# Reordering of the TensorE attention loop: score lead, value matmuls and running-max scores

A Trainium2 kernel in raw Bass, reviewed for correctness before it was run.

## The reference

~~~python
import numpy as np
import jax
import jax.numpy as jnp
def _softmax(x, axis=-1):
    return jax.nn.softmax(x, axis=axis)
def _gelu(x):
    return jax.nn.gelu(x, approximate=True)
def _silu(x):
    return jax.nn.silu(x)
def _sigmoid(x):
    return jax.nn.sigmoid(x)
def _layernorm(x, axis=-1, eps=1e-05):
    m = jnp.mean(x, axis=axis, keepdims=True)
    v = jnp.var(x, axis=axis, keepdims=True)
    return (x - m) / jnp.sqrt(v + eps)
def _scatter_add(tgt, idx, src, axis=0):
    return tgt.at[idx].add(src)
def _segment_sum(src, seg, n):
    return jax.ops.segment_sum(src, seg, n)
kernel_name = 'mk_recurrent_d1_jaxref_r4_ee35cf'
def setup_inputs(seed: int=0):
    np.random.seed(seed)
    _w = jnp.asarray
    def _L0_attn_setup():
        import jax, jax.numpy as jnp
        import numpy as np
        N_HEADS = 16
        ROPE_BASE = 10000.0
        def _rope(x):
            B, L, H, Dh = x.shape
            half = Dh // 2
            inv_freq = 1.0 / ROPE_BASE ** (jnp.arange(0, half, dtype=jnp.float32) / half)
            ang = jnp.arange(L, dtype=jnp.float32)[:, None] * inv_freq[None, :]
            cos = jnp.concatenate([jnp.cos(ang), jnp.cos(ang)], axis=-1).astype(x.dtype)
            sin = jnp.concatenate([jnp.sin(ang), jnp.sin(ang)], axis=-1).astype(x.dtype)
            cos = cos[None, :, None, :]
            sin = sin[None, :, None, :]
            x1, x2 = (x[..., :half], x[..., half:])
            rot = jnp.concatenate([-x2, x1], axis=-1)
            return x * cos + rot * sin
        key = jax.random.key(seed)
        k1, k2, k3 = jax.random.split(key, 3)
        B, L, D = (2, 512, 256)
        x = jax.random.normal(k1, (B, L, D), dtype=jnp.float32)
        w_qkv = jax.random.normal(k2, (3 * D, D), dtype=jnp.float32) * D ** (-0.5)
        w_out = jax.random.normal(k3, (D, D), dtype=jnp.float32) * D ** (-0.5)
        return {'x': x, 'w_qkv': w_qkv, 'w_out': w_out}
    _L0_attn_in = _L0_attn_setup()
    def _L0_ffn_setup():
        import jax, jax.numpy as jnp
        import numpy as np
        B, S, H, E, D = (4, 1024, 256, 8, 64)
        key = jax.random.key(seed)
        k0, k1, k2, k3, k4 = jax.random.split(key, 5)
        scale_h = 1.0 / np.sqrt(H)
        scale_d = 1.0 / np.sqrt(D)
        return {'x': jax.random.normal(k0, (B, S, H), dtype=jnp.float32), 'gate_w': jax.random.normal(k1, (E, H), dtype=jnp.float32) * scale_h, 'wg': jax.random.normal(k2, (E, H, D), dtype=jnp.float32) * scale_h, 'wu': jax.random.normal(k3, (E, H, D), dtype=jnp.float32) * scale_h, 'wd': jax.random.normal(k4, (E, D, H), dtype=jnp.float32) * scale_d}
    _L0_ffn_in = _L0_ffn_setup()
    _d = {'L0_attn_x': _L0_attn_in['x'], 'L0_attn_w_qkv': _L0_attn_in['w_qkv'], 'L0_attn_w_out': _L0_attn_in['w_out'], 'L0_ffn_gate_w': _L0_ffn_in['gate_w'], 'L0_ffn_wg': _L0_ffn_in['wg'], 'L0_ffn_wu': _L0_ffn_in['wu'], 'L0_ffn_wd': _L0_ffn_in['wd']}
    _x0 = _d['L0_attn_x']
    _d['L0_attn_x'] = jax.random.normal(jax.random.fold_in(jax.random.key(seed), 1), (2, 2048, 256), dtype=_x0.dtype)
    del _x0
    return _d
def reference(L0_attn_x, L0_attn_w_qkv, L0_attn_w_out, L0_ffn_gate_w, L0_ffn_wg, L0_ffn_wu, L0_ffn_wd):
    def _L0_attn_ref(x, w_qkv, w_out):
        import jax, jax.numpy as jnp
        import numpy as np
        N_HEADS = 16
        ROPE_BASE = 10000.0
        def _rope(x):
            B, L, H, Dh = x.shape
            half = Dh // 2
            inv_freq = 1.0 / ROPE_BASE ** (jnp.arange(0, half, dtype=jnp.float32) / half)
            ang = jnp.arange(L, dtype=jnp.float32)[:, None] * inv_freq[None, :]
            cos = jnp.concatenate([jnp.cos(ang), jnp.cos(ang)], axis=-1).astype(x.dtype)
            sin = jnp.concatenate([jnp.sin(ang), jnp.sin(ang)], axis=-1).astype(x.dtype)
            cos = cos[None, :, None, :]
            sin = sin[None, :, None, :]
            x1, x2 = (x[..., :half], x[..., half:])
            rot = jnp.concatenate([-x2, x1], axis=-1)
            return x * cos + rot * sin
        B, L, D = x.shape
        H = N_HEADS
        Dh = D // H
        qkv = jnp.einsum('bld,ed->ble', x, w_qkv)
        q, k, v = jnp.split(qkv, 3, axis=-1)
        q = q.reshape(B, L, H, Dh)
        k = k.reshape(B, L, H, Dh)
        v = v.reshape(B, L, H, Dh)
        q = _rope(q)
        k = _rope(k)
        scale = 1.0 / jnp.sqrt(jnp.asarray(Dh, dtype=x.dtype))
        scores = jnp.einsum('blhd,bmhd->bhlm', q, k) * scale
        attn = jax.nn.softmax(scores, axis=-1)
        out = jnp.einsum('bhlm,bmhd->blhd', attn, v).reshape(B, L, D)
        return jnp.einsum('bld,ed->ble', out, w_out)
    def _L0_ffn_ref(x, gate_w, wg, wu, wd):
        import jax, jax.numpy as jnp
        import numpy as np
        B, S, H, E, D = (4, 1024, 256, 8, 64)
        b, s, h = x.shape
        xf = x.reshape(-1, h)
        logits = jnp.einsum('th,eh->te', xf, gate_w)
        expert_idx = jnp.argmax(logits, axis=-1)
        onehot = jax.nn.one_hot(expert_idx, gate_w.shape[0], dtype=x.dtype)
        g = jnp.einsum('th,ehd->etd', xf, wg)
        u = jnp.einsum('th,ehd->etd', xf, wu)
        inter = jnp.square(jax.nn.relu(g)) * u
        inter = inter * onehot.T[:, :, None]
        out = jnp.einsum('etd,edh->th', inter, wd)
        return out.reshape(b, s, h)
    x = L0_attn_x
    xn = _layernorm(x, axis=-1)
    s = _L0_attn_ref(xn, L0_attn_w_qkv, L0_attn_w_out)
    g = _silu(_L0_ffn_ref(xn, L0_ffn_gate_w, L0_ffn_wg, L0_ffn_wu, L0_ffn_wd))
    x = x + s * g
    return x
_drawn_inputs = setup_inputs
def setup_inputs(seed=0):
    import zlib
    import numpy as np
    out = dict(_drawn_inputs(seed))
    spreads = {}
    factors = {}
    for name, (base, spread) in spreads.items():
        noise = np.random.default_rng([zlib.crc32(name.encode()), seed]).standard_normal(out[name].shape)
        drawn = base * np.exp(spread * noise) if base else spread * noise
        out[name] = jnp.asarray(drawn.astype(out[name].dtype))
    for name, factor in factors.items():
        out[name] = (out[name] * factor).astype(out[name].dtype)
    return out
~~~

## The kernel before

This version passed the check below.

Parts that the change does not touch are left out, as marked.

~~~python
import concourse.bass as bass
from concourse import mybir
from contextlib import ExitStack
def layer_kernel(nc, x_in, w_in, wout_in, wg_in, wu_in, wd_in, rope_in, ident_in, rank_in, out):
    F32, BF16, F32R = mybir.dt.float32, mybir.dt.bfloat16, mybir.dt.float32r
    ALU, ACT, AX = mybir.AluOpType, mybir.ActivationFunctionType, mybir.AxisListType
    B, L, D = 2, 2048, 256
    H, DH = 16, 16
    E, DE = 8, 64
    P = 128
    NT = B * L // P
    GT = 4
    NG = NT // GT
    W = GT * P
    KC = D // P
    KB = L // P
    XCUT = (0, GT, 2 * GT, 4 * GT, NT)
    LAG = 2
    HB = KB // 2
    UNITS = {t: ((t - HB - 4, 0),) for t in range(HB + 4, 2 * HB + 4)}
    late = [(q, 1) for q in range(HB)] + [(q, u) for q in range(HB, KB) for u in range(2)]
    UNITS.update({NT + LAG - 12 + i: tuple(late[2 * i:2 * i + 2]) for i in range(12)})
    NU = 2 * KB
    NF = NT + E - 1
    ZR = 3
    FG = 3
    XR = 3
    SC = 14
    FB = 2
    QK = 2 * D
    VG = D + E
    NPART = 2
    KR = 3 * DH
    KS = KR + NPART
    ABASE = 64
    HM = 2 * KC
    NM = NPART * HM
    NH = B * H
    QT = L // W
    SCALE = DH ** -0.5
    EPS = 1e-5
    NC = B * KC
    NR = 4
    CP = NH // 2 // NC
    LOADS = 6
    CUTS = 4
    NBB = 3
    PVB = 3
    AB = 4
    AHEAD = KB + 5
# ... lines 51 to 53 left out
    with ctx:
        def sb(name, shape, dt=F32):
            return ctx.enter_context(nc.sbuf_tensor(name, shape, dt))
        def sem(name):
            return ctx.enter_context(nc.semaphore(name))
        parts_d = nc.dram_tensor("parts_d", (NPART, 2, B * D, L), F32, kind="Internal").ap()
        onum_d = nc.dram_tensor("onum_d", (B * D, L), F32, kind="Internal").ap()
        orec_d = nc.dram_tensor("orec_d", (NH, L), F32, kind="Internal").ap()
        xs_d = nc.dram_tensor("xs_d", (NF * P, D), F32, kind="Internal").ap()
        ys_d = nc.dram_tensor("ys_d", (NF * P, D), F32, kind="Internal").ap()
# ... lines 64 to 77 left out
        ARENA = 18800
# ... lines 79 to 103 left out
        GROUPS_END = at[0]
# ... lines 105 to 107 left out
        HEADS_AT = at[0]
# ... lines 109 to 157 left out
        ps = ctx.enter_context(nc.psum_tensor("ps", [P, 8, 512], F32))
# ... lines 159 to 213 left out
        mrow_ready = sem("mrow_ready")
        shift_loaded = [sem(f"shift_loaded{i}") for i in range(2)]
        loaded = [sem(f"loaded{i}") for i in range(2)]
        scored = [sem(f"scored{i}") for i in range(NBB)]
        exp_done = [sem(f"exp_done{i}") for i in range(NBB)]
# ... lines 219 to 231 left out
        PSTORES = 16 * NPART * 2
        NW = 2
        NP = NH // 2
        BUSES = [[len(range((i - s) % NBB, KB * QT, NBB)) for i in range(NBB)] for s in range(2)]
        PAIR_BUSES = [BUSES[0][i] + BUSES[1][i] for i in range(NBB)]
        NB2 = KB // 2
        ENDT = KB // 2
        SETUP_STEPS = 7 * (len(XCUT) - 1)
# ... lines 240 to 243 left out
        def b_bank(s, kb, c):
            return (kb * QT + c + s) % NBB
        def b_before(pi, s, kb, c):
            bank = b_bank(s, kb, c)
            return pi * PAIR_BUSES[bank] + (s * BUSES[0][bank] + (kb * QT + c) // NBB)
        block = ctx.enter_context(nc.Block())
        def stack_loads(eng, head, qstack, kstack, base, done, cols=slice(0, L)):
# ... lines 251 to 256 left out
        def _(sp):
# ... lines 258 to 264 left out
            for p in range(NT // 2):
# ... lines 266 to 280 left out
                if p == NT // 4 - 1:
                    for i in range(2):
                        sp.wait_ge(parts_stored[i], PSTORES * NT // 8)
                    stack_loads(sp, 0, qs[0], ks[0], ABASE, a_loaded[0], slice(L // 2, L))
                    stack_loads(sp, 0, qs[0], ks[0], 0, loaded[0], slice(L // 2, L))
                if p == NT // 4 + 1:
                    stack_loads(sp, 1, qs[1], ks[1], ABASE, a_loaded[1])
                if p == NT // 4 + 2:
                    stack_loads(sp, 1, qs[1], ks[1], 0, loaded[1])
            def load_a(head, s):
                stack_loads(sp, head, qs[s], ks[s], ABASE, a_loaded[s])
            def load(head, s):
                stack_loads(sp, head, qs[s], ks[s], 0, loaded[s])
            def shift(head, s):
                sp.wait_ge(mrow_ready, head + 1)
                for q in range(4):
                    sp.dma_start(qs[s][KR:KS, :].rearrange("a (t q i) -> a t q i", q=4, i=32)[:, :, q, :],
                                 mrow[32 * q:32 * (q + 1), :]).then_inc(shift_loaded[s], 16)
            def store_sums(head, s, pi):
                sp.wait_ge(o_out[s], past(pi + 1))
                sp.wait_ge(rec_stored[s], past(pi * 16))
                sp.dma_start(spread[s], osb[s][0:P:32, :]).then_inc(spread_in[s], 16)
                for c in range(QT):
                    sp.dma_start(onum_d[bass.ds(head * DH, DH), c * W:(c + 1) * W],
                                 osb[s][32 * c + 1:32 * c + 1 + DH, :]).then_inc(o_stored[s], 16)
# ... lines 306 to 309 left out
            def load_chunk(m, p0, p1):
# ... lines 311 to 314 left out
                for s in range(2):
                    sp.wait_ge(o_stored[s], past(16 * QT * (m * CP + p1)))
                sp.dma_start(onum[rows, m, :], onum_d[m * P + rows.start:m * P + rows.stop, :]).then_inc(chunk_loaded, 16)
                for s in range(2):
# ... lines 319 to 352 left out
            def pair(pi, between=None):
                for s in range(2):
# ... lines 355 to 358 left out
                    if not known or n + 3 < NH:
                        sp.wait_ge(a_scored[1], n * KB + KB)
                        load_a(n + 3, 1 - s)
                    if between and s:
                        between()
                    store_sums(n, s, pi)
                    if not known or n + 2 < NH:
                        sp.wait_ge(scored[b_bank(s, KB - 1, QT - 1)], b_before(pi, s, KB - 1, QT - 1) + 1)
                        load(n + 2, s)
                    store_inverse(n, s, pi)
# ... lines 369 to 386 left out
        def _(act):
# ... lines 388 to 421 left out
            def high_part(t):
                p, half = divmod(t, 2)
                act.wait_ge(pt_done, t + 1)
                if p >= 2 and half == 0:
                    act.wait_ge(parts_stored[p % 2], p // 2 * PSTORES)
                nc.scalar.copy(pst[p % 2][:, 0:HM, half * P:(half + 1) * P].bitcast(F32R),
# ... lines 428 to 434 left out
            for t in range(NT):
                n, j = divmod(t, GT)
                qkv_copy(t)
                if j < 2 and n + 1 < NG:
                    xt_copy(n + 1, j)
                if t >= LAG:
# ... lines 441 to 455 left out
            def experts():
                turned_out(0)
                for i in range(NF + 2):
# ... lines 459 to 465 left out
                    if i >= 2:
                        act.wait_ge(y_done, i - 1)
                        g, z = divmod(i - 2, FG)
                        if g >= XR and z == 0:
                            act.wait_ge(y_stored[g % XR], g // XR * 16)
                        nc.scalar.activation(ysb[g % XR][:, z, :], ps[:, AB + 3, 0:D], ACT.Silu).then_inc(y_out, 1)
                act.wait_ge(xs_out, NF)
                nc.scalar.activation(xsT[0][:, 0, 0:1], xsT[0][:, 0, 0:1], ACT.Exp)
            def sums_out(s, pi):
                act.wait_ge(pv_done[1], past(pi * KB + (s + 1) * NB2))
                act.wait_ge(spread_in[s], past(pi * 16))
                act.wait_ge(o_stored[s], past(pi * (16 * QT)))
                nc.scalar.copy(osb[s], ps[:, PVB, :]).then_inc(o_out[s], 1)
            def exps(pi, s, first):
                for kb in range(KB):
                    act.wait_ge(pv_done[kb % 2], past(pi * KB + (s * NB2 + kb // 2)))
                    for c in range(QT):
                        bank = b_bank(s, kb, c)
                        act.wait_ge(scored[bank], b_before(pi, s, kb, c) + 1)
                        nc.scalar.activation(prob[kb % 2][:, c * W:(c + 1) * W], ps[:, bank, :], ACT.Exp,
                                             scale=SCALE).then_inc(exp_done[bank], 1)
                        if kb == 0 and c == 2 and not first:
                            sums_out(1 - s, pi - 1 + s)
            exps(0, 0, True)
# ... lines 490 to 506 left out
        def _(dve):
# ... lines 508 to 605 left out
            def cut_maxima(k, head, head_slot, slot_before=None, uses=None):
                if k == 0:
                    if isinstance(head, int) and head == 0:
                        dve.wait_ge(e_reduced, NU)
                    else:
# ... lines 611 to 615 left out
                if k == 1:
                    link(nc.vector.tensor_copy(mpart[:, 0:KB].bitcast(F32R), best_m), wait=False)
                elif k == 2:
                    link(nc.vector.tensor_tensor(mpart[:, KB:2 * KB].bitcast(F32R), best_m, mpart[:, 0:KB], ALU.subtract),
                         wait=False)
                elif k == 3:
                    if uses is not None:
                        dve.wait_ge(shift_loaded[slot_before], uses)
                    nc.vector.transpose(mrow, mpart).then_inc(mrow_ready, 1)
            routed = [0]
# ... lines 626 to 661 left out
            for k in range(CUTS):
                cut_maxima(k, 0, 0)
            for t in range(KB, AHEAD):
                for u in range(2):
                    reduce(t, t // KB, t % KB, u)
# ... lines 667 to 670 left out
            def step(pi, last_pair, s, kb):
                g = pi * (2 * KB) + (s * KB + kb)
                ahead = kb + AHEAD - KB
                coming = not (last_pair and s == 1)
                if kb == 4:
                    invert(1 - s, pi + s)
                for u in range(2):
                    if not last_pair or (s == 0 and ahead < KB):
                        reduce(g + AHEAD, (s + 1 + ahead // KB) % 2, ahead % KB, u)
                    k = 2 * (ahead - KB) + u + 1
                    if 0 <= k < CUTS and coming:
                        cut_maxima(k, pi * 2 + (s + 1), 1 - s, s, (pi + 1) * 64)
            def pair(pi, last_pair):
# ... lines 684 to 717 left out
            for b in range(B):
                for i in range(ENDT):
                    n = b * ENDT + i
                    if n == ENDT - 2:
                        dve.wait_ge(chunk_loaded, 16 * 2 * (NC + 1))
                        for t in range(QT):
                            sl = onum[:, NC - 1, t * W:(t + 1) * W]
                            nc.vector.tensor_tensor(sl, sl, orec[:, t * W:(t + 1) * W], ALU.mult).then_inc(normed, 1)
# ... lines 726 to 735 left out
        def _(pool):
# ... lines 737 to 744 left out
            TT = nc.gpsimd.tensor_tensor
            nc.gpsimd.memset(zeros, 0.0).then_inc(pads_zeroed, 1)
            step(nc.gpsimd.memset(ones_b[:], 1.0))
            step(nc.gpsimd.affine_select(before_b[:], ones_b[:], [[1, P]], ALU.is_gt, 0.0, base=0, channel_multiplier=-1))
            nc.gpsimd.iota(steps_of, [[P, NT]], base=0, channel_multiplier=0, allow_small_or_imprecise_dtypes=True)
            nc.gpsimd.iota(tile_no, [[1, NF]], base=0, channel_multiplier=0, allow_small_or_imprecise_dtypes=True)
            for i in range(2):
                nc.gpsimd.memset(held[i][:, 0:KB, :], 0.0)
            for s in range(2):
                ins = nc.gpsimd.memset(vst[s], 1.0)
            ins.then_inc(consts_ready, 1)
            def add_turned(t):
                pool.wait_ge(rotated, t + 1)
                if t >= 2:
                    pool.wait_ge(pt_done, t - 1)
                TT(rq[t % 2], ra[t % 2], rb[t % 2], ALU.add).then_inc(rope_done, 1)
            for t in range(NT):
                add_turned(t)
            def route():
                pool.wait_ge(won_ready, 1)
                d, i = 1, 0
                while d < NT:
                    if d == 1:
                        step(nc.gpsimd.tensor_copy(held[1][:, KB:, :], won))
                        i = 1
                    a, b = held[i], held[1 - i]
                    step(TT(b[:, KB:, :], a[:, KB:, :], a[:, KB - d:KB - d + NT, :], ALU.add))
                    i, d = 1 - i, 2 * d
                so_far = held[i]
                nc.gpsimd.tensor_copy(own_b, so_far[:, KB + NT - 1, :]).then_inc(own_ready, 1)
                return so_far
            def place(so_far):
                pool.wait_ge(off_ready, 1)
                full = [P, NT, E]
                step(TT(hit, so_far[:, KB:, :], off.unsqueeze(1).to_broadcast(full), ALU.add))
                step(TT(hit, hit, won, ALU.mult))
                for n in (4, 2):
                    step(TT(hit[:, :, 0:n], hit[:, :, 0:n], hit[:, :, n:2 * n], ALU.add))
                step(TT(pos_f.unsqueeze(2), hit[:, :, 0:1], hit[:, :, 1:2], ALU.add))
                step(nc.gpsimd.tensor_copy(pos, pos_f))
                pool.wait_ge(rows_zeroed, 16 * (NF // ZR))
                pool.wait_ge(xn_ready, NG)
            def scatter(lo, hi):
                for t in range(lo, hi):
                    if t:
                        pool.wait_ge(rows_sorted, 16 * t)
                    nc.gpsimd.indirect_dma_start(xs_d, bass.IndirectOffsetOnAxis(ap=pos[:, t:t + 1], axis=0),
                                                 gate[:, t, :], None).then_inc(rows_sorted, 16)
            def collect(lo, hi):
                if lo == 0:
                    for i in range(XR):
                        pool.wait_ge(y_stored[i], 16 * len(range(i, NF // FG, XR)))
                    pool.wait_ge(rows_sorted, 16 * NT)
                for t in range(lo, hi):
                    if t:
                        pool.wait_ge(gate_ready, 16 * t)
                    nc.gpsimd.indirect_dma_start(gate[:, t, :], None, ys_d,
                                                 bass.IndirectOffsetOnAxis(ap=pos[:, t:t + 1], axis=0)).then_inc(gate_ready, 16)
            def stage(b, j, s, pi):
                pool.wait_ge(o_out[s], past(pi))
                h = j * 2 + s
                pool.wait_ge(consts_ready, 1)
                nc.gpsimd.tensor_copy(vst[s][:, :, 1:1 + DH],
                                      v_sb[:, b * KB:(b + 1) * KB, bass.ds(h * DH, DH)]).then_inc(v_staged[s], 1)
            def weigh(m):
                pool.wait_ge(chunk_loaded, 16 * 2 * (m + 1))
                nc.gpsimd.tensor_tensor(onum[:, m, :], onum[:, m, :], orec, ALU.mult).then_inc(chunk_weighed, 1)
            for s in range(2):
                stage(0, 0, s, 0)
            so_far = route()
            place(so_far)
            scatter(0, SC)
            stage(0, 1, 0, 1)
            scatter(SC, 2 * SC)
            stage(0, 1, 1, 1)
            scatter(2 * SC, NT)
            pool.wait_ge(v_staged[1], 2)
            pool.wait_ge(pt_done, NT)
            pool.wait_ge(pt_out, NT)
            nc.gpsimd.memset(wd2[DE:P, :, :], 0.0).then_inc(pads_zeroed, 1)
            pool.wait_ge(pads_zeroed, 2)
            for i in range(2):
                ins = nc.gpsimd.memset(inter[i][:, DE:P], 0.0)
            ins.then_inc(pads_zeroed, 1)
            pool.wait_ge(pads_zeroed, 3)
            for s in range(2):
                stage(0, FB, s, FB)
            collect(0, SC)
            stage(0, FB + 1, 0, FB + 1)
            collect(SC, 2 * SC)
            stage(0, FB + 1, 1, FB + 1)
            collect(2 * SC, NT)
            for m in range(1, NC):
                b, first = divmod(m * CP, H // 2)
                with pool.Fori(first, first + CP) as j:
                    for s in range(2):
                        stage(b, j, s, j + b * (H // 2))
                weigh(m - 1)
        @block.tensor
        def _(pe):
            pe.wait_ge(counters_set, 1)
            pe.wait_ge(first_loaded, 16 * 2)
            def turn_x(n, i):
                pe.wait_ge(xn_ready, n + 1)
                if n or i:
                    pe.wait_ge(xt_out, n * 2 + i)
                for j in range(2 * i, 2 * i + 2):
                    for k in range(KC):
                        last = nc.tensor.transpose(ps[:, 4, (2 * k + j % 2) * P:(2 * k + j % 2 + 1) * P],
                                                   gate[:, n * GT + j, k * P:(k + 1) * P], ident[:])
                last.then_inc(xt_done, 1)
            def qkv(t):
                n, j = divmod(t, GT)
                o = 2 * (t % 2)
                if j == 0:
                    pe.wait_ge(xt_out, n * 2 + 2)
                if t >= 2:
                    pe.wait_ge(qkv_out, t - 1)
                for k in range(KC):
                    xt = xnT[n % 2][:, k, j * P:(j + 1) * P]
                    nc.tensor.matmul(ps[:, o, :], xt, w_sb[:, k, 0:QK], start=(k == 0), stop=(k == KC - 1))
                    last = nc.tensor.matmul(ps[:, o + 1, 0:VG], xt, w_sb[:, k, QK:QK + VG],
                                            start=(k == 0), stop=(k == KC - 1))
                last.then_inc(qkv_done, 1)
            def turn_q(t):
                pe.wait_ge(rope_done, t + 1)
                if t:
                    pe.wait_ge(pt_out, t)
                for q in range(HM):
                    last = nc.tensor.transpose(ps[:, 5, q * P:(q + 1) * P], rq[t % 2][:, q * P:(q + 1) * P], ident[:])
                last.then_inc(pt_done, 1)
            def score_early(n, t, u):
                if n:
                    pe.wait_ge(e_reduced, n)
                else:
                    pe.wait_ge(half_loaded, 16 * 2 * LOADS)
                if n == HB:
                    pe.wait_ge(a_loaded[0], 16 * LOADS)
                    pe.wait_ge(loaded[0], 16 * LOADS)
                for h, base in enumerate((ABASE, 0)):
                    last = nc.tensor.matmul(ps[:, 6 + h, :], qs[0][base:base + KR, t * P:(t + 1) * P].bitcast(F32R),
                                            ks[0][base:base + KR, (2 * u + h) * W:(2 * u + h + 1) * W].bitcast(F32R),
                                            start=True, stop=True)
                last.then_inc(e_scored, 1)
            early = [0]
            def early_score(slot, i):
                units = UNITS.get(slot, ())
                if i < len(units):
                    score_early(early[0], *units[i])
                    early[0] += 1
            turn_x(0, 0)
            turn_x(0, 1)
            for t in range(NT):
                n, j = divmod(t, GT)
                qkv(t)
                early_score(t, 0)
                if j < 2 and n + 1 < NG:
                    turn_x(n + 1, j)
                if t >= LAG:
                    turn_q(t - LAG)
                early_score(t, 1)
            for t in range(NT, NT + LAG):
                early_score(t, 0)
                turn_q(t - LAG)
                early_score(t, 1)
            def score_a(t, head_slot, tile, c):
                u, half = divmod(c, 2)
                if half == 0:
                    pe.wait_ge(a_reduced[u], past(t - KB))
                ins = nc.tensor.matmul(ps[:, AB + c, :], qs[head_slot][ABASE:ABASE + KR, tile * P:(tile + 1) * P].bitcast(F32R),
                                       ks[head_slot][ABASE:ABASE + KR, c * W:(c + 1) * W].bitcast(F32R), start=True, stop=True)
                if half:
                    ins.then_inc(a_scored[u], 1)
            def score(pi, s, kb, c):
                bank = b_bank(s, kb, c)
                pe.wait_ge(exp_done[bank], past(b_before(pi, s, kb, c)))
                nc.tensor.matmul(ps[:, bank, :], ks[s][0:KS, kb * P:(kb + 1) * P].bitcast(F32R),
                                 qs[s][0:KS, c * W:(c + 1) * W].bitcast(F32R), start=True, stop=True).then_inc(scored[bank], 1)
            def weigh_values(pi, s, kb):
                if kb == 0:
                    pe.wait_ge(v_staged[s], pi + 1)
                    pe.wait_ge(o_out[1 - s], past(pi + s))
                for c in range(1, QT):
                    pe.wait_ge(exp_done[b_bank(s, kb, c)], past(b_before(pi, s, kb, c) + 1))
                for c in range(QT):
                    last = nc.tensor.matmul(ps[32 * c:32 * (c + 1), PVB, :], vst[s][:, kb, :],
                                            prob[kb % 2][:, c * W:(c + 1) * W],
                                            start=(kb == 0), stop=(kb == KB - 1))
                last.then_inc(pv_done[kb % 2], 1)
            pe.wait_ge(pt_out, NT)
            pe.wait_ge(qkv_out, NT)
            pe.wait_ge(a_loaded[1], 16 * LOADS)
            pe.wait_ge(e_reduced, NU)
            for t in range(KB, AHEAD):
                for c in range(QT):
                    score_a(t, t // KB, t % KB, c)
            pe.wait_ge(own_ready, 1)
            nc.tensor.matmul(ps[:, 0, 0:E], before_b[:], own_b, start=True, stop=True)
            nc.tensor.matmul(ps[:, 0, E:2 * E], ones_b[:], own_b, start=True, stop=True).then_inc(counts_done, 1)
            pe.wait_ge(counts_out, 1)
            pe.wait_ge(loaded[0], 16 * LOADS)
            pe.wait_ge(shift_loaded[0], 64)
            for c in range(QT - 1):
                score(0, 0, 0, c)
            def pair(pi, last_pair):
                for s in range(2):
                    for kb in range(KB):
                        g = pi * (2 * KB) + (s * KB + kb)
                        ahead = kb + AHEAD - KB
                        with_a = not last_pair or (s == 0 and ahead < KB)
                        with_b = not (last_pair and s == 1 and kb == KB - 1)
                        a_slot = (s + 1 + ahead // KB) % 2
                        b_slot, b_pi = (s, pi) if kb < KB - 1 else (1 - s, pi + s)
                        if with_a and ahead % KB == 0:
                            pe.wait_ge(a_loaded[a_slot], (pi + 2) * (16 * LOADS))
                        for c in range(QT):
                            if c == 0:
                                score(pi, s, kb, QT - 1)
                            elif with_b:
                                if c == 1 and kb == KB - 1:
                                    pe.wait_ge(loaded[b_slot], (pi + 1 + s) * (16 * LOADS))
                                    pe.wait_ge(shift_loaded[b_slot], (pi + 1 + s) * 64)
                                score(b_pi, b_slot, (kb + 1) % KB, c - 1)
                            if with_a:
                                score_a(g + AHEAD, a_slot, ahead % KB, c)
                        weigh_values(pi, s, kb)
            def turn_sorted(i):
                g, z = divmod(i, FG)
                if z == 0:
                    pe.wait_ge(xs_loaded[g % XR], (g // XR + 1) * 16)
                if i:
                    pe.wait_ge(xs_out, i)
                for k in range(KC):
                    last = nc.tensor.transpose(ps[:, AB, k * P:(k + 1) * P], xs[g % XR][:, z, k * P:(k + 1) * P], ident[:])
                last.then_inc(xs_turned, 1)
            def experts():
                pe.wait_ge(expert_ready, 1)
                pe.wait_ge(expert_weights, 16 * 6)
                pe.wait_ge(pads_zeroed, 3)
                for u in range(2):
                    pe.wait_ge(a_reduced[u], past(FB * 2 * KB + AHEAD - KB))
                turn_sorted(0)
                which = {0: pe.value_load(expert[0:1, 0:1], min_val=0, max_val=E - 1)}
                for i in range(NF + 2):
                    if i < NF:
                        pe.wait_ge(xs_out, i + 1)
                        if i:
                            pe.wait_ge(relu_done, i)
                            pe.wait_ge(hu_ready, i)
                        for k in range(KC):
                            last = nc.tensor.matmul(ps[:, AB + 1, 0:2 * DE], xsT[i % 2][:, k, :],
                                                    wgu[:, k, bass.ds(which[i], 1), :], start=(k == 0), stop=(k == KC - 1))
                        last.then_inc(hid_done, 1)
                    if i + 1 < NF:
                        which[i + 1] = pe.value_load(expert[0:1, i + 1:i + 2], min_val=0, max_val=E - 1)
                        turn_sorted(i + 1)
                    if 1 <= i <= NF:
                        pe.wait_ge(inter_ready, i)
                        if i >= 2:
                            pe.wait_ge(inter_out, i - 1)
                        nc.tensor.transpose(ps[:, AB + 2, 0:P], inter[(i - 1) % 2], ident[:]).then_inc(inter_turned, 1)
                    if i >= 2:
                        pe.wait_ge(inter_out, i - 1)
                        if i >= 3:
                            pe.wait_ge(y_out, i - 2)
                        nc.tensor.matmul(ps[:, AB + 3, 0:D], interT[(i - 2) % 2], wd2[:, bass.ds(which.pop(i - 2), 1), :],
                                         start=True, stop=True).then_inc(y_done, 1)
                pe.wait_ge(hu_ready, NF)
                pe.wait_ge(inter_out, NF)
                pe.wait_ge(y_out, NF)
            with pe.Fori(0, FB) as pi:
                pair(pi, False)
            experts()
            with pe.Fori(FB, NP - 1) as pi:
                pair(pi, False)
            pair(NP - 1, True)
            for b in range(B):
                for i in range(ENDT):
                    n = b * ENDT + i
                    if n == 0:
                        pe.wait_ge(wo_loaded, 16)
                    if i == 0:
                        pe.wait_ge(chunk_weighed, min(KC * (b + 1), NC - 1))
                        pe.wait_ge(a_reduced[0], past(NH * KB - KB))
                    if b == B - 1:
                        pe.wait_ge(normed, i // 2 + 1)
                    if n == PVB:
                        pe.wait_ge(o_out[1], past(NP))
                    if n >= 4:
                        pe.wait_ge(res_ready[n % 4], n // 4)
                    for t in range(2):
                        for k in range(KC):
                            last = nc.tensor.matmul(ps[:, i % 4, t * D:(t + 1) * D],
                                                    onum[:, b * KC + k, (2 * i + t) * P:(2 * i + t + 1) * P], wo_sb[:, k, :],
                                                    start=(k == 0), stop=(k == KC - 1))
                    last.then_inc(proj_done, 1)
def kernel(L0_attn_x, L0_attn_w_qkv, L0_attn_w_out, L0_ffn_gate_w, L0_ffn_wg, L0_ffn_wu, L0_ffn_wd):
    import numpy as np
    import concourse.bacc as bacc
    from concourse import mybir
    from concourse.bass_utils import run_bass_kernel_spmd
    def rows(a):
        return np.ascontiguousarray(a.reshape(-1, 128, a.shape[-1]).transpose(1, 0, 2))
    x = np.ascontiguousarray(L0_attn_x)
    e, d, f = L0_ffn_wg.shape
    length, half = x.shape[1], 8
    inv = np.float32(1.0) / np.float32(10000.0) ** (np.arange(half, dtype=np.float32) / np.float32(half))
    ang = np.arange(length, dtype=np.float32)[:, None] * inv[None, :].astype(np.float32)
    table = np.concatenate([np.cos(ang), np.sin(ang), -np.sin(ang)], axis=-1).astype(np.float32)
    arrays = {
        "x": x,
        "w": rows(np.concatenate([np.asarray(L0_attn_w_qkv), np.asarray(L0_ffn_gate_w)], axis=0).T),
        "wout": rows(np.asarray(L0_attn_w_out).T),
        "wg": rows(np.asarray(L0_ffn_wg).transpose(1, 0, 2).reshape(d, e * f)),
        "wu": rows(np.asarray(L0_ffn_wu).transpose(1, 0, 2).reshape(d, e * f)),
        "wd": rows(np.asarray(L0_ffn_wd).reshape(e * f, d)),
        "rope": np.tile(rows(table), (1, x.shape[0], 1)),
        "ident": np.eye(128, dtype=np.float32),
        "rank": np.tile(np.arange(e, 0, -1, dtype=np.float32), (128, 1)),
    }
    nc = bacc.Bacc("TRN2", target_bir_lowering=False, num_devices=1)
    args, feed = [], {}
    for name, a in arrays.items():
        feed[f"in_{name}"] = a
        args.append(nc.dram_tensor(f"in_{name}", a.shape, mybir.dt.from_np(a.dtype), kind="ExternalInput").ap())
    args.append(nc.dram_tensor("out", x.shape, mybir.dt.float32, kind="ExternalOutput").ap())
    layer_kernel(nc, *args)
    got = run_bass_kernel_spmd(nc, [feed], core_ids=[0])
    return got.results[0]["out"]
~~~

## The change

The change lets TensorE score a full key block ahead of the value matmuls: all four query chunks of block 0 are scored before the loop, and each step then scores the four chunks of the next block. `weigh_values` moves up to the third chunk of the step, so ScalarE gets its `pv_done` earlier and the last `score_a` chunks fill the tail. The waits for the next head's operands move to the top of the step. The aim is to keep the exponentials on ScalarE fed across block and head boundaries.

~~~diff
--- before.py
+++ after.py
@@ -943,9 +943,9 @@
             nc.tensor.matmul(ps[:, 0, E:2 * E], ones_b[:], own_b, start=True, stop=True).then_inc(counts_done, 1)
             pe.wait_ge(counts_out, 1)
             pe.wait_ge(loaded[0], 16 * LOADS)
             pe.wait_ge(shift_loaded[0], 64)
-            for c in range(QT - 1):
+            for c in range(QT):
                 score(0, 0, 0, c)
             def pair(pi, last_pair):
                 for s in range(2):
                     for kb in range(KB):
@@ -956,19 +956,20 @@
                         a_slot = (s + 1 + ahead // KB) % 2
                         b_slot, b_pi = (s, pi) if kb < KB - 1 else (1 - s, pi + s)
                         if with_a and ahead % KB == 0:
                             pe.wait_ge(a_loaded[a_slot], (pi + 2) * (16 * LOADS))
+                        if with_b and kb == KB - 1:
+                            pe.wait_ge(loaded[b_slot], (pi + 1 + s) * (16 * LOADS))
+                            pe.wait_ge(shift_loaded[b_slot], (pi + 1 + s) * 64)
                         for c in range(QT):
-                            if c == 0:
-                                score(pi, s, kb, QT - 1)
-                            elif with_b:
-                                if c == 1 and kb == KB - 1:
-                                    pe.wait_ge(loaded[b_slot], (pi + 1 + s) * (16 * LOADS))
-                                    pe.wait_ge(shift_loaded[b_slot], (pi + 1 + s) * 64)
-                                score(b_pi, b_slot, (kb + 1) % KB, c - 1)
-                            if with_a:
+                            if with_b:
+                                score(b_pi, b_slot, (kb + 1) % KB, c)
+                            if c == 2:
+                                weigh_values(pi, s, kb)
+                                if with_a:
+                                    score_a(g + AHEAD, a_slot, ahead % KB, 2)
+                            elif with_a:
                                 score_a(g + AHEAD, a_slot, ahead % KB, c)
-                        weigh_values(pi, s, kb)
             def turn_sorted(i):
                 g, z = divmod(i, FG)
                 if z == 0:
                     pe.wait_ge(xs_loaded[g % XR], (g // XR + 1) * 16)
~~~

## The check

The check is the build for the chip, then a run in the instruction-level simulator with its race detector on. The run must end, and the outputs must be finite and agree with the reference within bounds. The ways it can end:

A. it passes
B. a data race: two accesses to the same memory (SBUF, PSUM or DRAM) that nothing orders, a PSUM bank conflict among them
C. a semaphore race: a wait that different increments can meet, or an increment or clear that is not ordered with a wait and can change what the wait sees
D. deadlock or hang: instructions wait on each other for ever, whether the build finds the cycle, the simulator stops, or the run times out
E. NaN or inf turns up in an output or on the way
F. wrong values: finite, but they differ from the reference by more than the check allows
G. a read of memory that was never written or still holds another tile's data, or an access out of bounds
H. the build refuses the kernel: no space, an operand or instruction that the hardware rules do not allow, or a check of the builder such as low-precision accumulation
I. the chip stops the program with an error

## The review, before the run

Only TensorE's order changes, so the question is whether its new program order still meshes with ScalarE, VectorE and the queues.

**Score banks.** `score` cycles three banks (`NBB = 3`) and waits `exp_done[bank]` for every earlier use of its bank. Inside a head, score index m waits for the exponential of m-3.
- At step kb, chunk c scores index 4(kb+1)+c and waits for exponential 4kb+c+1.
- For c = 0..2 this is an exponential of block kb, whose scores are already issued.
- For c = 3 it is the first exponential of block kb+1. ScalarE reaches it once `pv_done` covers block kb-1, so the steady state is safe.

**Preamble.** The fourth score, `score(0, 0, 0, 3)`, uses bank 0 and waits for the exponential of `score(0, 0, 0, 0)`. For block 0, ScalarE's first attention call, `exps(0, 0, True)`, needs only scored data and preset counters. Safe.

**Head change inside a pair.** `sums_out` runs after exponential c = 2 of the new head and waits for the old head's last `weigh_values`. That is now issued right after next-head score c = 2. Score c = 3 waits only for exponential c = 0, which comes before `sums_out`. Safe.

**Hoisted waits.** `mrow_ready` is produced at VectorE's step kb = 12, and `shift` then fills `shift_loaded`. Waiting at the top of kb = 15 closes no cycle.

**Bank 3 and `prob`.** At kb = 0 `weigh_values` still waits `o_out[1 - s]`. Each `exps` block still waits `pv_done[kb % 2]`. No new PSUM collision or overwrite appears.

**Banks 4 to 7.** Each `score_a` pair still waits `a_reduced[u]`, and chunks 0 to 3 keep their order. Counts are unchanged.

**The break between pairs FB-1 and FB.** This deserves the least trust. TensorE runs `with pe.Fori(0, FB) as pi: pair(pi, False)`, then `experts()`, then the remaining pairs. At pi = 1, s = 1, kb = 15, `with_b` is true, so the step scores block 0 of pair 2.

The old code issued only chunks 0..2 there, on banks 0, 1 and 2. They needed only exponentials of pair 1. The new code also issues `score(2, 0, 0, 3)`:
- The bank is (0*4 + 3 + 0) % 3 = 0.
- `BUSES[0][0]` = 22 and `BUSES[1][0]` = 21, so `PAIR_BUSES[0]` = 43.
- `b_before` = 2*43 + 3//3 = 87, and pairs 0 and 1 supply 86 increments of `exp_done[0]`.
- The 87th is the exponential of (pair 2, s 0, kb 0, c 0).

ScalarE's call sequence after `exps(0, 0, True)` is not shown, but the earlier version fixes it. `exps` is one uninterrupted sweep of 16 blocks. Old TensorE issued only three scores of pair 2 before its expert phase, so a ScalarE that called `exps(FB, 0, ...)` before `experts()` would have hung on the fourth. The old version passed, so ScalarE's `experts()` comes after `exps(FB - 1, 1, ...)` and before `exps(FB, 0, ...)`.

In the new order TensorE stops at `pe.wait_ge(exp_done[bank], past(...))` for the 87th exponential. ScalarE is in `experts()`, at `turned_out(0)`, which needs the transpose from `turn_sorted(0)`. That transpose is in TensorE's `experts()`, behind the blocked score. Each engine waits for the other.

`past` does not loosen this. The waits on `counters_set` and the pairing of `past(n)` with initial waits of zero point to a constant preset, and the same helper guards every other reuse of the banks in `score`.

**Remaining classes.** Shapes, dtypes, slices and arithmetic are unchanged. The last step of the last pair has `with_b` and `with_a` false and still reaches `weigh_values` at c = 2.

Chances: A 5%, B 1%, C 1%, D 90%, E 0.5%, F 1%, G 0.5%, H 0.5%, I 0.5%.

Forecast: D.

## The result

The version deadlocked.

~~~text
DeadlockException: Deadlock detected!
simulate(): machine quiescent with 15 timeline(s) still parked — deadlock:
  core 0 I-2177: parked on SemWait { wait: SyncWait { sync_type: semaphore, id: 139, ant_name: Some("xs_turned"), wait_mode: sem_ge_imm, wait_value: Some(1), wait_reg: None }, receive_overhead_ns: 8 }
  core 0 I-2179: parked on DeviceAcquire { device: Engine { engine: Activation, component: WAIT_STAGE }, role: OTHER, parts: DeviceParts { mask: 65535, mode: 0 } }
  core 0 I-2181: parked on DeviceAcquire { device: Engine { engine: Activation, component: WAIT_STAGE }, role: OTHER, parts: DeviceParts { mask: 65535, mode: 0 } }
  core 0 I-2183: parked on DeviceAcquire { device: Engine { engine: Activation, component: WAIT_STAGE }, role: OTHER, parts: DeviceParts { mask: 65535, mode: 0 } }
  core 0 I-2185: parked on DeviceAcquire { device: Engine { engine: Activation, component: WAIT_STAGE }, role: OTHER, parts: DeviceParts { mask: 65535, mode: 0 } }
  core 0 I-2187: parked on DeviceAcquire { device: Engine { engine: Activation, component: WAIT_STAGE }, role: OTHER, parts: DeviceParts { mask: 65535, mode: 0 } }
  core 0 I-326: parked on SemWait { wait: SyncWait { sync_type: semaphore, id: 148, ant_name: Some("y_out"), wait_mode: sem_ge_imm, wait_value: Some(3), wait_reg: None }, receive_overhead_ns: 0 }
  core 0 I-3758: parked on SemWait { wait: SyncWait { sync_type: semaphore, id: 161, ant_name: Some("a_scored1"), wait_mode: sem_ge_reg, wait_value: None, wait_reg: Some("DVE_tmp_3753") }, receive_overhead_ns: 7 }
  core 0 I-3759: parked on DeviceAcquire { device: Engine { engine: DVE, component: WAIT_STAGE }, role: OTHER, parts: DeviceParts { mask: 65535, mode: 0 } }
  core 0 I-4780: parked on SemWait { wait: SyncWait { sync_type: semaphore, id: 180, ant_name: Some("o_out1"), wait_mode: sem_ge_imm, wait_value: Some(3), wait_reg: None }, receive_overhead_ns: 8 }
  core 0 I-6575: parked on DeviceAcquire { device: Engine { engine: PE, component: WAIT_STAGE }, role: OTHER, parts: DeviceParts { mask: 65535, mode: 0 } }
  core 0 I-6575: parked on SemWait { wait: SyncWait { sync_type: semaphore, id: 172, ant_name: Some("exp_done0"), wait_mode: sem_ge_reg, wait_value: None, wait_reg: Some("PE_tmp_6572") }, receive_overhead_ns: 29 }
  core 0 I-6576: parked on DeviceAcquire { device: Engine { engine: PE, component: WAIT_STAGE }, role: OTHER, parts: DeviceParts { mask: 65535, mode: 0 } }
  core 0 I-6577: parked on DeviceAcquire { device: Engine { engine: PE, component: WAIT_STAGE }, role: OTHER, parts: DeviceParts { mask: 65535, mode: 0 } }
[cut]
~~~

## The repair

A later version passed the same check. Against the failing version:

~~~diff
--- before.py
+++ after.py
@@ -940,34 +940,35 @@
                     score_a(t, t // KB, t % KB, c)
             pe.wait_ge(own_ready, 1)
             nc.tensor.matmul(ps[:, 0, 0:E], before_b[:], own_b, start=True, stop=True)
             nc.tensor.matmul(ps[:, 0, E:2 * E], ones_b[:], own_b, start=True, stop=True).then_inc(counts_done, 1)
             pe.wait_ge(counts_out, 1)
             pe.wait_ge(loaded[0], 16 * LOADS)
             pe.wait_ge(shift_loaded[0], 64)
             for c in range(QT):
                 score(0, 0, 0, c)
-            def pair(pi, last_pair):
+            def pair(pi, last_pair, hold=False):
                 for s in range(2):
                     for kb in range(KB):
+                        held_back = hold and s == 1 and kb == KB - 1
                         g = pi * (2 * KB) + (s * KB + kb)
                         ahead = kb + AHEAD - KB
                         with_a = not last_pair or (s == 0 and ahead < KB)
                         with_b = not (last_pair and s == 1 and kb == KB - 1)
                         a_slot = (s + 1 + ahead // KB) % 2
                         b_slot, b_pi = (s, pi) if kb < KB - 1 else (1 - s, pi + s)
                         if with_a and ahead % KB == 0:
                             pe.wait_ge(a_loaded[a_slot], (pi + 2) * (16 * LOADS))
                         if with_b and kb == KB - 1:
                             pe.wait_ge(loaded[b_slot], (pi + 1 + s) * (16 * LOADS))
                             pe.wait_ge(shift_loaded[b_slot], (pi + 1 + s) * 64)
                         for c in range(QT):
-                            if with_b:
+                            if with_b and not (held_back and c == QT - 1):
                                 score(b_pi, b_slot, (kb + 1) % KB, c)
                             if c == 2:
                                 weigh_values(pi, s, kb)
                                 if with_a:
                                     score_a(g + AHEAD, a_slot, ahead % KB, 2)
                             elif with_a:
                                 score_a(g + AHEAD, a_slot, ahead % KB, c)
             def turn_sorted(i):
                 g, z = divmod(i, FG)
@@ -1007,21 +1008,23 @@
                     if i >= 2:
                         pe.wait_ge(inter_out, i - 1)
                         if i >= 3:
                             pe.wait_ge(y_out, i - 2)
                         nc.tensor.matmul(ps[:, AB + 3, 0:D], interT[(i - 2) % 2], wd2[:, bass.ds(which.pop(i - 2), 1), :],
                                          start=True, stop=True).then_inc(y_done, 1)
                 pe.wait_ge(hu_ready, NF)
                 pe.wait_ge(inter_out, NF)
                 pe.wait_ge(y_out, NF)
-            with pe.Fori(0, FB) as pi:
+            with pe.Fori(0, FB - 1) as pi:
                 pair(pi, False)
+            pair(FB - 1, False, hold=True)
             experts()
+            score(FB, 0, 0, QT - 1)
             with pe.Fori(FB, NP - 1) as pi:
                 pair(pi, False)
             pair(NP - 1, True)
             for b in range(B):
                 for i in range(ENDT):
                     n = b * ENDT + i
                     if n == 0:
                         pe.wait_ge(wo_loaded, 16)
                     if i == 0:
~~~

## Which parts matter

Each of these was run through the same check:

- only the part of the repair at lines 949 to 952 (from `def pair(pi, last_pair):`) of the failing version: deadlocked, as before
- the repair without its part at lines 964 to 964 (from `if with_b:`) of the failing version: deadlocked, as before
- the repair without its part at lines 1016 to 1019 (from `with pe.Fori(0, FB) as pi:`) of the failing version: deadlocked, as before

## Why

**The fault.** The step now runs `score(b_pi, b_slot, (kb + 1) % KB, c)` for all four chunks. Before the change the fourth chunk of a block was scored at the start of its own step, by `score(pi, s, kb, QT - 1)`. At the last step of the first TensorE loop (pi = FB - 1 = 1, s = 1, kb = 15) the moved call becomes `score(2, 0, 0, 3)`.

Its bank is (0*4 + 3 + 0) % 3 = 0. `BUSES[0][0]` is 22 and `BUSES[1][0]` is 21, so `PAIR_BUSES[0]` is 43. `b_before` is 2*43 + 3//3 = 87. Pairs 0 and 1 make 86 increments of `exp_done[0]`. The 87th is the exponential of chunk 0 in block 0 of pair 2.

**The cycle, in code order.**
- TensorE: `score(2, 0, 0, 3)` is inside `with pe.Fori(0, FB) as pi:`. After the loop comes `experts()`, whose `turn_sorted(0)` is the first to increment `xs_turned`.
- ScalarE: `experts()` begins with `turned_out(0)`. The exponentials of pair 2 come after it. Those calls are left out above, but the earlier version issued only three scores of pair 2 before its expert phase, and it passed.

TensorE therefore waits for an exponential that follows ScalarE's `experts()`. ScalarE waits there for a transpose that follows TensorE's blocked score.

**The message.** I-6575 on PE is parked on `exp_done0` with a register value, which fits a wait inside the `Fori`. I-2177 is parked on `xs_turned` at 1, and the five timelines listed next wait for the Activation engine's stage. The engine of I-2177 is not named; that it is ScalarE is read from those five and from `turned_out(0)`, whose body is left out. The DVE wait on `a_scored1` follows as well: that semaphore is incremented by `score_a` chunk 3, which stands just behind the blocked score.

**The repair.** Three pieces work together.
- `def pair(pi, last_pair, hold=False):` and `held_back` name the one step concerned. Alone they change nothing, and the run deadlocked.
- `if with_b and not (held_back and c == QT - 1):` withholds the fourth score. Without it the score is still issued too early, and the run deadlocked.
- The loop is cut to `pe.Fori(0, FB - 1)`, followed by `pair(FB - 1, False, hold=True)` and, after `experts()`, `score(FB, 0, 0, QT - 1)`. Without this part nothing passes `hold=True`, and the run deadlocked. The last trip leaves the `Fori` because only that trip must differ.

This cures the fault. The same score is issued once, behind the same `exp_done` wait, at a place where ScalarE can supply the 87th exponential. The held step still issues `score_a` chunk 3, so the `a_scored` counts do not change.

**Not at fault.** The four-chunk preamble, the hoisted `loaded` and `shift_loaded` waits and the earlier `weigh_values` all remain in the version that passed.

**Not settled.** The register's value is not printed, so the trip rests on the arithmetic and on the runs of parts. The body of `past` and ScalarE's call sequence are left out. The engine holding the `o_out1` wait is not named. Whether the new order saves time is not shown.

## On a chip

The kernel would hang on a chip too, since the cycle lies in the program order of two engines and in semaphore values that can never be reached. The Trainium skill's "Debugging Trainium Hangs" names an unsatisfiable set of semaphore waits as a cause of kernel hangs, and its "TensorE: Matmul & The Clock Gate" says that only weight loads are pulled ahead while matmuls stay in order. The rest is inferred from the code and the tool's list; no chip run is shown.

## The review in hindsight

The review forecast D and named the place. The deciding step was to take the last trip of the first loop apart from the steady state and count the bank: "`b_before` = 2*43 + 3//3 = 87, and pairs 0 and 1 supply 86 increments of `exp_done[0]`."

The second step that mattered was placing ScalarE's `experts()` without seeing the calls. The review argued that the old TensorE order, which passed, would have hung if `exps(FB, 0, ...)` came first. The tool's list fits this: a wait on `xs_turned` at 1 is parked, and the instructions listed next wait for the Activation engine's stage.

The general argument about score banks was correct for steps inside a head, and the review did not carry it over the break between the two loops. Its reading of `past` as a constant offset was inferred from code outside that helper. The run does not contradict it, though the wait's value is not printed. No real flaw shows.

## What to carry to other kernels

When one engine is made to run further ahead, check the lead at every place where the loop is split by another phase, not only in the steady state. There, count the increments that the other engine can make before it enters its side of that phase, and compare them with the wait that has been moved forward. If work must be held back at such a break, issue it once, after the phase, and check that every later count still holds.
